# A change to a kernel

A Trainium2 kernel in raw Bass. Each change is traced through the code before it is run; then its result is given, and at the end why.

## The inputs

From the reference program:

~~~python
kernel_name = 'mk_hybrid_d1_jaxref_r8_54b01c'
~~~

The reference program's inputs, by name, type and shape:

~~~text
L0_attn_a_x: float32 [16, 256, 128]
L0_attn_a_Wq: float32 [128, 128]
L0_attn_a_bq: float32 [128]
L0_attn_a_Wk: float32 [128, 128]
L0_attn_a_bk: float32 [128]
L0_attn_a_Wv: float32 [128, 128]
L0_attn_a_bv: float32 [128]
L0_attn_a_Wo: float32 [128, 128]
L0_attn_a_bo: float32 [128]
L0_attn_b_w_attn: float32 [128, 384]
L0_attn_b_b_attn: float32 [384]
L0_attn_b_w_proj: float32 [128, 128]
L0_attn_b_b_proj: float32 [128]
L0_ffn_w_gate: int32 [384, 128]
L0_ffn_w_up: int32 [384, 128]
L0_ffn_w_down: int32 [128, 384]
~~~

## The kernel

This version passes the check below. Parts that the changes do not touch are left out, as marked.

~~~python
from contextlib import ExitStack
import concourse.bass as bass
from concourse import mybir
import numpy as np
F32 = mybir.dt.float32
BF16 = mybir.dt.bfloat16
F32R = mybir.dt.float32r
I32 = mybir.dt.int32
ALU = mybir.AluOpType
ACT = mybir.ActivationFunctionType
AX = mybir.AxisListType
B, T, D, H = 16, 256, 128, 16
HD = D // H
P = 128
# ... lines 15 to 18 left out
SCALE = float(np.float32(1.0) / np.sqrt(np.float32(HD)))
STACKS = 4
PARTS = 3
STACK = PARTS * PARTS * HD
# ... lines 23 to 28 left out
BISECTIONS = 28
W_SCALE = float(np.float32(1.0 / 127.0))
Q = 4
SEM = 16
ITEMS = 2 * B
# ... lines 34 to 39 stand in the diff
WB_COLS = 898
CC = dict(ident=0, cos=128, sin=384, invk=640, seg=896)
CC_COLS = 1152
CO = dict(mask=0, maskT=128, key_rows=256, query_rows=512)
CO_COLS = 768
ONCE = dict(set_v=-14, ones=-31, bulk=-22, sum_bias=20, fold_bias=22, cast_masks=24, cast_weights=40)
# ... lines 46 to 62 left out
def allocate(nc, ctx):
# ... lines 64 to 66 left out
    m.x = sb("x", [P, B * TT, D])
    m.x2 = sb("x2", [P, B * TT, D])
    m.wa = sb("wa", [P, WA_COLS])
# ... lines 70 to 74 left out
    m.cc = sb("cc", [P, CC_COLS])
# ... lines 76 to 82 left out
    m.bias = sb("out_bias", [P, 2, D])
# ... lines 84 to 107 left out
    m.ts = sb("rope_sin_terms", [P, 2, T])
    m.qk = sb("qk", [P, 2, T])
# ... lines 110 to 122 left out
    m.xb = sb("x_plus_bias", [P, TT, D])
    m.z8 = sb("top8", [P, 2, H, TT, 8])
    m.cs = sb("top8_sums", [P, H, TT, 8])
    m.excess = sb("excess", [P, B, H, TT])
# ... lines 127 to 134 left out
    m.z_rows, m.z_work = m.tc, m.ts
    m.banks = ctx.enter_context(nc.psum_tensor("banks", [P, 8, 512], F32))
    m.passed = {e.engine: ctx.enter_context(nc.semaphore(f"passed_{n}"))
                for n, e in (("sp", nc.sync), ("pool", nc.gpsimd), ("dve", nc.vector), ("act", nc.scalar), ("pe", nc.tensor))}
# ... lines 139 to 141 left out
def v_soft(v, tt, first):
    halves = v[:, tt, 0:528].rearrange("p (g x) -> p g x", g=2)[:, :, 0:256]
    return halves.rearrange("p g (e c) -> p g e c", c=32)[:, :, :, first:first + HD]
def v_plain(v, tt):
    groups = v[:, tt, 0:V_ROW].rearrange("p (g x) -> p g x", g=Q)[:, :, 0:128]
    return groups.rearrange("p g (i c) -> p g i c", c=32)[:, :, :, 0:HD]
def is_soft(n):
    return n < B
def wait(eng, s, value):
    if value > 0:
        eng.wait_ge(s, value)
# ... lines 153 to 176 stand in the diff
    if n == ITEMS - 1 and what in EARLIER_LAST:
        nearer = 19 if what == "fxT" else 21
    if n == ITEMS - 2 and what in LATER_LAST_BUT_ONE:
        nearer = 14 if what == "hid0" else 5
    at = AT[what] if is_soft(n) else PLAIN.get(what, AT[what])
    return 16 * n + at - nearer
TURNS = {what: {turn(n, what): n for n in range(ITEMS)} for what in AT}
def due(step, what):
    return TURNS[what].get(step)
def spare_products(step):
    if step in SPARE:
        return SPARE[step]
    return SPARE_SCORES if 0 <= step < SPARE_END and not any(dense_uses(step)) else 0
DENSE_USES = ("q", "k", "v", "fxT", "shift", "gu0", "gu1", "gu2", "xT", "down", "proj")
DENSE_BANKS = (5, 6, 7)
# ... lines 192 to 204 stand in the diff
        eng.sem_inc(m.passed[eng.engine], 1)
    elif value > 0:
        eng.wait_ge(s, value)
class Programs:
    pass
def general_programs(nc, ctx, m, io):
    def sem(name):
        return ctx.enter_context(nc.semaphore(f"g_{name}"))
# ... lines 213 to 221 left out
    q_split = sem("q_split")
    k_split = sem("k_split")
# ... lines 224 to 275 left out
    def sp_program(sp):
        def batch(b):
            wait_apart(m, sp, q_split, b + 1)
            wait_apart(m, sp, k_split, b + 1)
# ... lines 280 to 286 left out
            for rep in range(PARTS):
                rows = slice(rep * PARTS * HD, (rep + 1) * PARTS * HD)
                sp.dma_start(qs[rows, :, :], q_rows[rep * HD:(rep + PARTS) * HD]).then_inc(stack_loaded, SEM)
                sp.dma_start(ks[rows, :, :], k_rows[0:PARTS * HD]).then_inc(stack_loaded, SEM)
            wait_apart(m, sp, dense_free, used(b, "shift") + 1)
# ... lines 292 to 295 left out
        sp.wait_ge(stored, B * SEM)
    def pool_program(pool):
        def split(b, which):
            step, done, store, each = ((q_step, q_split, q_stored, 2 * SEM), (k_step, k_split, k_stored, SEM))[which]
            qk = m.qk[:, which, :]
            wait_apart(m, pool, dense_free, used(b, "q") + 1)
            wait_apart(m, pool, store, b * each)
            pool.tensor_copy(m.parts[:, 0, which, :], qk).then_inc(step, 1)
            wait_apart(m, pool, step, b * 3 + 1)
            pool.tensor_tensor(qk, qk, m.parts[:, 0, which, :], ALU.subtract).then_inc(step, 1)
            wait_apart(m, pool, step, b * 3 + 2)
            pool.tensor_copy(m.parts[:, 1, which, :], qk).then_inc(step, 1)
            wait_apart(m, pool, step, b * 3 + 3)
            pool.tensor_tensor(m.parts[:, 2, which, :], qk, m.parts[:, 1, which, :], ALU.subtract).then_inc(done, 1)
        def batch(b):
            wait_apart(m, pool, var_ready, b * TT + TT)
            pool.tensor_scalar(m.a_ve[:, :], m.a_mv[:, :, 1], EPS, None, ALU.add).then_inc(eps_added, 1)
# ... lines 313 to 332 left out
            pool.tensor_scalar(m.f_ve[:, :], m.f_mv[:, :, 1], EPS, None, ALU.add).then_inc(f_eps, 1)
# ... lines 334 to 336 left out
    def dve_program(dve):
        def bisect_head(b, h):
            wait_apart(m, dve, scores_ready, b * H + (h + 1))
            bank = score_banks[:, h % 2, :]
# ... lines 341 to 383 left out
            dve.tensor_scalar(m.nm[:, 0, h, :], m.z_sum[:, :], -1.0, None, ALU.mult).then_inc(reduced, 1)
        def batch(b):
# ... lines 386 to 391 left out
            for tt in range(TT):
                dve.tensor_scalar(m.a_xhat[:, tt, :], tile(m.x, b, tt), m.a_mv[:, tt, 0:1], m.a_rstd[:, tt:tt + 1],
                                  ALU.subtract, ALU.mult).then_inc(xhat_ready, 1)
            wait_apart(m, dve, dense_full, used(b, "q") + 1)
            dve.tensor_scalar(m.qk[:, 0, :], dense[:, 0:T], w[:, at["bq"]:at["bq"] + 1], SCALE, ALU.add, ALU.mult)
            dve.tensor_scalar(m.qk[:, 1, :], dense[:, T:2 * T], w[:, at["bk"]:at["bk"] + 1], None,
                              ALU.add).then_inc(dense_free, 1)
            wait_apart(m, dve, dense_full, used(b, "v") + 1)
            bv = w[:, at["bv"]:at["bv"] + D].rearrange("p (g i d) -> p g i d", g=Q, d=HD)
            for tt in range(TT):
                ins = dve.tensor_tensor(v_plain(v, tt),
# ... lines 403 to 409 left out
            dve.tensor_tensor(m.x2[:, bass.ds(b * TT, TT), :], dense[:, 0:TT * D].rearrange("p (q d) -> p q d", q=TT),
                              m.xb[:, :, :], ALU.add).then_inc(dense_free, 1)
# ... lines 412 to 418 left out
            for tt in range(TT):
                dve.tensor_scalar(m.f_xhat[:, tt, :], tile(m.x2, b, tt), m.f_mv[:, tt, 0:1], m.f_rstd[:, tt:tt + 1],
                                  ALU.subtract, ALU.mult).then_inc(f_xhat, 1)
            for c in range(NC_H):
                wait_apart(m, dve, f_gate_read, b * NC_H + (c + 1))
                dve.scalar_tensor_tensor(m.t1[:, 0, :], m.th[:, 0, :], 1.0, gate_up_bank[:, T:2 * T], ALU.add,
                                         ALU.mult).then_inc(f_times, 1)
                wait_apart(m, dve, f_times, b * NC_H + (c + 1))
                dve.tensor_tensor(m.hid[:, c, :], m.t1[:, 0, :], m.g05[:, 0, :], ALU.mult).then_inc(f_hidden, 1)
            wait_apart(m, dve, f_down, b + 1)
            dve.tensor_tensor(m.x2[:, bass.ds(b * TT, TT), :], turn_bank[:, 0:TT * D].rearrange("p (q d) -> p q d", q=TT),
                              m.x2[:, bass.ds(b * TT, TT), :], ALU.add).then_inc(f_done, 1)
        batches(dve, batch)
    def act_program(act):
        def batch(b):
            wait_apart(m, act, dense_full, used(b, "xT") + 1)
            act.copy(m.a_xT[:, :], dense[:, 0:T]).then_inc(dense_free, 1)
            wait_apart(m, act, dense_full, used(b, "shift") + 1)
# ... lines 437 to 447 left out
            for c in range(NC_H):
                wait_apart(m, act, f_gate_up, b * NC_H + (c + 1))
                act.activation(m.th[:, 0, :], gate_up_bank[:, 0:T], ACT.Tanh, scale=0.5)
                act.activation(m.g05[:, 0, :], gate_up_bank[:, 0:T], ACT.Copy, scale=0.5).then_inc(f_gate_read, 1)
        batches(act, batch)
    def pe_program(pe):
        def batch(b):
# ... lines 455 to 481 left out
            wait_apart(m, pe, dense_free, used(b, "shift"))
# ... lines 483 to 532 left out
    programs.sp = sp_program
# ... lines 534 to 538 left out
def main_phase(nc, ctx, m, io):
    def sem(name):
        return ctx.enter_context(nc.semaphore(name))
# ... lines 542 to 581 left out
    q_split = sem("q_split")
    k_split = sem("k_split")
# ... lines 584 to 600 left out
    pv_done = sem("pv_done")
    ot_ready = sem("ot_ready")
    ot_stored = sem("ot_stored")
    oc_loaded = sem("oc_loaded")
    den_loaded = sem("den_loaded")
# ... lines 606 to 611 stand in the diff
    hid_ready = sem("hid_ready")
    out_stored = sem("out_stored")
    flag_step = sem("flag_step")
    counted = sem("counted")
    main_done = sem("main_done")
    q_image = nc.dram_tensor("q_image", [5, P, T], BF16, kind="Internal").ap()
    k_image = nc.dram_tensor("k_image", [PARTS, P, T], BF16, kind="Internal").ap()
    o_image = nc.dram_tensor("o_image", [2, Q, 4, HD, T], F32, kind="Internal").ap()
# ... lines 620 to 624 left out
    ident = m.cc[:, CC["ident"]:CC["ident"] + P]
# ... lines 626 to 634 left out
    last_rows = (m.tc[:, 0, :], m.tc[:, 1, :], m.ts[:, 0, :])
    place = number_dense_uses()
    def bank(use, n):
        return m.banks[:, DENSE_BANKS[place[use, n][1]], :]
    def wait_filled(eng, use, n):
        turn, i = place[use, n]
        eng.wait_ge(full[i], turn + 1)
    def wait_freed(eng, use, n):
        turn, i = place[use, n]
        eng.wait_ge(freed[i], turn + 1)
# ... lines 645 to 649 left out
    def frees(ins, use, n):
        ins.then_inc(freed[place[use, n][1]], 1)
    def q_loads(n):
        return 3 * n + max(n - B, 0)
    def weights(n):
        return (m.wa, WA) if is_soft(n) else (m.wb, WB)
    def tiles(x, n):
        b = n % B
        return x[:, b * TT:(b + 1) * TT, :]
    def home(n):
        return m.x if is_soft(n) else m.x2
    general = general_programs(nc, ctx, m, io)
    with nc.Block() as block:
        @block.sync
        def _(sp):
            def store_q(n):
                sp.wait_ge(q_split, n + 1)
# ... lines 667 to 669 left out
                sp.dma_start(q_image[0:3].rearrange("s p t -> p s t"), m.parts[:, :, 0, :]).then_inc(q_stored, SEM)
                sp.dma_start(q_image[3:5].rearrange("s p t -> p s t"), m.parts[:, 0:2, 0, :]).then_inc(q_stored, SEM)
            def store_k(n):
                sp.wait_ge(k_split, n + 1)
                wait(sp, k_loaded, n * (3 * SEM))
# ... lines 675 to 680 stand in the diff
                wait(sp, shifted_ready, (n - STACKS + 1) * H)
                first, last, loaded = (0, H // 2, first_q_loaded) if n == 0 else (0, H, q_loaded)
                for rep in range(PARTS):
                    rows = slice(rep * PARTS * HD, (rep + 1) * PARTS * HD)
                    sp.dma_start(m.qs[r][rows, first:last, :], q_rows[rep * HD:(rep + PARTS) * HD, first:last])\
                      .then_inc(loaded, SEM)
                if not is_soft(n):
                    sp.dma_start(m.qs[r][STACK:SHIFTED, :, :], m.zero_rows[:, :]).then_inc(q_loaded, SEM)
            def load_k(n):
# ... lines 690 to 693 left out
                for rep in range(PARTS):
                    rows = slice(rep * PARTS * HD, (rep + 1) * PARTS * HD)
                    sp.dma_start(m.ks[r][rows, first:last, :], k_rows[0:PARTS * HD, first:last]).then_inc(loaded, SEM)
            def load_other_heads():
                for rep in range(PARTS):
                    rows = slice(rep * PARTS * HD, (rep + 1) * PARTS * HD)
                    sp.dma_start(m.qs[0][rows, H // 2:H, :], q_rows[rep * HD:(rep + PARTS) * HD, H // 2:H])\
                      .then_inc(q_loaded, SEM)
                for rep in range(PARTS):
                    rows = slice(rep * PARTS * HD, (rep + 1) * PARTS * HD)
                    sp.dma_start(m.ks[0][rows, H // 2:H, :], k_rows[0:PARTS * HD, H // 2:H]).then_inc(k_loaded, SEM)
            def load_shift(n):
                wait_freed(sp, "shift", n)
# ... lines 707 to 728 left out
            def load_rden(n):
                sp.wait_ge(rden_stored, (n + 1) * SEM)
                wait(sp, ocn_ready, n)
                src = r_image.rearrange("h (o t) -> h o t", o=1).broadcast_to((H, HD, T))
                sp.dma_start(m.rden[:, :], src).then_inc(rden_loaded, SEM)
            def store_x(n):
                wait_freed(sp, "down", n)
                sp.dma_start(tiles(out_d, n), tiles(m.x2, n)).then_inc(out_stored, SEM)
            sp.dma_start(m.x[:, 0:TT, :], x_d[:, 0:TT, :]).then_inc(x_loaded, SEM)
            sp.dma_start(m.cc[:, 0:CC["cos"]], io["consts"][:, 0:CC["cos"]]).then_inc(ident_loaded, SEM)
            sp.dma_start(m.wa[:, 0:WA["v"]], io["wa"][:, 0:WA["v"]]).then_inc(wqk_loaded, SEM)
            sp.dma_start(m.cc[:, CC["cos"]:CC["invk"]], io["consts"][:, CC["cos"]:CC["invk"]]).then_inc(rope_loaded, SEM)
            sp.dma_start(m.wa[:, WA["v"]:], io["wa"][:, WA["v"]:]).then_inc(wvo_loaded, SEM)
            sp.dma_start(m.x[:, TT:NEAR * TT, :], x_d[:, TT:NEAR * TT, :]).then_inc(x_near_loaded, SEM)
            for step in range(FIRST_STEP, LAST_STEP):
                if step == ONCE["ones"]:
# ... lines 745 to 750 stand in the diff
                    store_out(n)
                if (n := due(step, "store_q")) is not None:
                    store_q(n)
                if (n := due(step, "store_k")) is not None:
                    store_k(n)
                if (n := due(step, "load_q")) is not None:
                    load_q(n)
                if (n := due(step, "load_out")) is not None and is_soft(n):
                    load_out(n)
                if (n := due(step, "load_k")) is not None:
                    load_k(n)
                    if n == 0:
                        load_other_heads()
                if (n := due(step, "store_rden")) is not None and is_soft(n):
                    store_rden(n)
                if (n := due(step, "load_rden")) is not None and is_soft(n):
                    load_rden(n)
                if (n := due(step, "store_x")) is not None and not is_soft(n):
                    store_x(n)
            sp.wait_ge(flag_step, 3)
            redo = sp.value_load(m.redo[0:1, 0:1], min_val=0, max_val=1)
            sp.wait_ge(out_stored, B * SEM)
# ... lines 773 to 776 left out
        def _(pool):
            def rstd_a(n):
                pool.wait_ge(a_var, n * TT + TT)
                pool.tensor_scalar(m.a_neg[:, :], m.a_mv[:, :, 0], -1.0, None, ALU.mult).then_inc(a_rstd, 1)
# ... lines 781 to 784 left out
                pool.tensor_tensor(m.a_bias[:, :], m.a_neg[:, :], m.a_rstd[:, :], ALU.mult).then_inc(a_bias, 1)
            def rstd_f(n):
                pool.wait_ge(f_var, n * TT + TT)
                pool.tensor_scalar(m.f_neg[:, :], m.f_mv[:, :, 0], -1.0, None, ALU.mult).then_inc(f_rstd, 1)
# ... lines 789 to 791 left out
                pool.wait_ge(f_rstd, 2 * n + 2)
                pool.tensor_tensor(m.f_bias[:, :], m.f_neg[:, :], m.f_rstd[:, :], ALU.mult).then_inc(f_bias, 1)
            def split(n, which):
                step, done, stored, each = ((q_step, q_split, q_stored, 2 * SEM), (k_step, k_split, k_stored, SEM))[which]
# ... lines 796 to 802 stand in the diff
                    pool.wait_ge(step, base)
                wait(pool, stored, n * each)
                pool.tensor_copy(high, qk).then_inc(step, 1)
                pool.wait_ge(step, base + 1)
                pool.tensor_tensor(qk, qk, high, ALU.subtract).then_inc(step, 1)
                pool.wait_ge(step, base + 2)
                pool.tensor_copy(middle, qk).then_inc(step, 1)
                pool.wait_ge(step, base + 3)
                pool.tensor_tensor(low, qk, middle, ALU.subtract).then_inc(done, 1)
            def split_shift(n):
                if is_soft(n):
                    pool.wait_ge(reduced, (n + 1) * H)
                else:
                    pool.wait_ge(tau_step, (n - B) * 3 + 3)
                if n > 0:
                    wait_filled(pool, "shift", n - 1)
# ... lines 819 to 827 left out
            def note_excess(n):
                pool.wait_ge(tau_step, (n - B) * 3 + 3)
                pool.tensor_tensor(m.excess[:, n - B, :, :], m.z8[:, n % 2, :, :, 7], m.nm[:, n % STACKS, :, :], ALU.add)\
                    .then_inc(excess_ready, 1)
            def add_bias(n):
# ... lines 833 to 836 left out
                kind = 0 if is_soft(n) else 1
                for tt in range(TT):
                    pool.tensor_tensor(m.xb[:, tt, :], tiles(m.x, n)[:, tt, :], m.bias[:, kind, :], ALU.add)\
                        .then_inc(xb_ready, 1)
            def normalise(n):
# ... lines 842 to 845 left out
                pool.tensor_tensor(m.ocn[:, :], m.oc[:, :], m.rden[:, :], ALU.mult).then_inc(ocn_ready, 1)
            def hidden(n, c):
                wait_freed(pool, f"gu{c}", n)
                if n > 0:
                    wait_filled(pool, "down", n - 1)
                k = (n * NC_H + c) % 3
                pool.tensor_tensor(m.hid[:, c, :], m.t1[:, k, :], m.g05[:, k, :], ALU.mult).then_inc(hid_ready, 1)
# ... lines 853 to 868 left out
            for step in range(FIRST_STEP, LAST_STEP):
# ... lines 870 to 893 left out
                if (n := due(step, "v")) is not None and B <= n < B + STACKS:
# ... lines 895 to 901 left out
        def _(dve):
            def stats_a(n):
# ... lines 904 to 907 left out
                elif is_soft(n):
                    dve.wait_ge(x_rest_loaded[x_piece(n)], SEM)
                else:
                    wait_freed(dve, "down", n - B)
                for tt in range(TT):
                    dve.bn_stats(m.a_stats[:, tt, :], tiles(m.x, n)[:, tt, :]).then_inc(a_stats, 1)
            def aggregate_a(n):
# ... lines 915 to 919 left out
                dve.tensor_scalar(m.a_ve[:, :], m.a_mv[:, :, 1], EPS, None, ALU.add).then_inc(a_eps, 1)
# ... lines 921 to 924 left out
            def aggregate_f(n):
# ... lines 926 to 930 left out
                dve.tensor_scalar(m.f_ve[:, :], m.f_mv[:, :, 1], EPS, None, ALU.add).then_inc(f_eps, 1)
            def rope_cos(n, which, use):
                wait(dve, (q_split, k_split)[which], n)
                if n == 0:
                    dve.wait_ge(rope_loaded, SEM)
                    dve.wait_ge(wqk_loaded, SEM)
                wait_filled(dve, use, n)
# ... lines 938 to 943 stand in the diff
                frees(dve.scalar_tensor_tensor(m.ts[:, which, :], bank(use, n)[:, T:2 * T], m.wa[:, bias:bias + 1],
                                               m.cc[:, CC["sin"]:CC["sin"] + T], ALU.add, ALU.mult), use, n)
            def split_first_k():
                qk = m.qk[:, 1, :]
                high, middle, low = (m.parts[:, s, 1, :] for s in range(PARTS))
                wait_freed(dve, "k", 0)
                dve.tensor_tensor(qk, m.tc[:, 1, :], m.ts[:, 1, :], ALU.add).then_inc(k_step, 1)
                dve.wait_ge(k_step, 1)
                dve.tensor_copy(high, qk).then_inc(k_step, 1)
                dve.wait_ge(k_step, 2)
                dve.tensor_tensor(qk, qk, high, ALU.subtract).then_inc(k_step, 1)
                dve.wait_ge(k_step, 3)
                dve.tensor_copy(middle, qk).then_inc(k_step, 1)
                dve.wait_ge(k_step, 4)
                dve.tensor_tensor(low, qk, middle, ALU.subtract).then_inc(k_split, 1)
            def reduce_head(n, h):
                dve.wait_ge(scores_ready, n * H + (h + 1))
                scores = score_banks[:, h % 2, :]
                if is_soft(n):
                    dve.tensor_reduce(m.nm[:, n % STACKS, h, :], scores.rearrange("p (q k) -> p q k", q=TT), AX.X,
                                      ALU.max, negate=True).then_inc(reduced, 1)
                else:
                    if h == 0:
                        wait(dve, excess_ready, n - B - 1)
# ... lines 968 to 975 left out
            def last_hidden(n, c):
                wait_freed(dve, f"gu{c}", n)
                k = (n * NC_H + c) % 3
                dve.scalar_tensor_tensor(last_rows[c], bank(f"gu{c}", n)[:, 0:T], 0.5 * W_SCALE * W_SCALE, m.t1[:, k, :],
                                         ALU.mult, ALU.mult).then_inc(last_hid_ready, 1)
            def tau(n):
                b = n - B
# ... lines 983 to 986 left out
                dve.tensor_tensor_scan(cs, m.cc[:, CC["seg"]:CC["seg"] + 256], z, 0.0, ALU.mult,
                                       ALU.add).then_inc(tau_step, 1)
                dve.wait_ge(tau_step, b * 3 + 1)
                dve.scalar_tensor_tensor(cs, cs, -1.0, m.cc[:, CC["invk"]:CC["invk"] + 256], ALU.add,
                                         ALU.mult).then_inc(tau_step, 1)
# ... lines 992 to 1009 left out
            def up_times(n, c):
# ... lines 1011 to 1014 left out
                frees(dve.scalar_tensor_tensor(m.t1[:, turn % 3, :], m.th[:, turn % 3, :], 1.0, bank(use, n)[:, T:2 * T],
                                               ALU.add, ALU.mult), use, n)
            def residual_f(n):
                wait_filled(dve, "down", n)
                x = tiles(home(n), n)
                frees(dve.tensor_tensor(x, bank("down", n)[:, 0:TT * D].rearrange("p (q d) -> p q d", q=TT), x, ALU.add),
                      "down", n)
            def cast_masks():
# ... lines 1023 to 1026 left out
                dve.tensor_scalar(m.bq_scaled[:, :], m.wb[:, WB["bq"]:WB["bq"] + 1], SCALE, None,
                                  ALU.mult).then_inc(bq_ready, 1)
            def cast_weights():
                for which, name in enumerate(("key_rows", "query_rows")):
                    dve.tensor_copy(m.mask_rows[:, which, :], m.co[0:MASK_ROWS, CO[name]:CO[name] + T])\
# ... lines 1032 to 1034 left out
                dve.tensor_scalar(m.wf[:, :], m.wf_int[:, :], W_SCALE, None, ALU.mult).then_inc(dequantised, 1)
            def fold_bias():
                dve.wait_ge(bias_summed, 1)
                dve.tensor_tensor(m.bias[:, 0, :], out_bank[:, 0:D], m.wa[:, WA["bo"]:WA["bo"] + D],
                                  ALU.add).then_inc(bias_ready, 1)
                dve.tensor_tensor(m.bias[:, 1, :], out_bank[:, D:2 * D], m.wb[:, WB["bo"]:WB["bo"] + D],
                                  ALU.add).then_inc(bias_ready, 1)
            for step in range(FIRST_STEP, LAST_STEP):
# ... lines 1043 to 1054 left out
                if (n := due(step, "residual")) is not None:
                    residual(n)
                if (n := due(step, "f_bn")) is not None:
                    stats_f(n)
                if (n := due(step, "f_aggr")) is not None:
# ... lines 1060 to 1072 stand in the diff
                if (n := due(step, "invert")) is not None and is_soft(n):
                    invert(n)
                if (n := due(step, "a_bn")) is not None:
                    stats_a(n)
                if (n := due(step, "a_aggr")) is not None:
# ... lines 1078 to 1085 left out
                if (n := due(step, "f_residual")) is not None:
# ... lines 1087 to 1090 left out
                if step == FLAG["found"]:
                    dve.wait_ge(excess_ready, B)
# ... lines 1093 to 1104 left out
        def _(act):
            def take_xT(n):
# ... lines 1107 to 1109 left out
                frees(act.copy(m.a_xT[:, :], bank("xT", n)[:, 0:T]), "xT", n)
            def take_qk(n):
                wait(act, q_split, n)
                wait(act, k_split, n)
                if n == B:
                    act.wait_ge(bq_ready, 1)
                wait_filled(act, "q", n)
# ... lines 1117 to 1122 stand in the diff
                    wait_filled(act, "xT", n - 1)
                for tt in range(TT):
                    act.activation(m.a_xhat[:, tt, :], tiles(m.x, n)[:, tt, :], ACT.Identity, bias=m.a_bias[:, tt:tt + 1],
                                   scale=m.a_rstd[:, tt:tt + 1]).then_inc(a_xhat, 1)
            def norm_f(n):
# ... lines 1128 to 1130 left out
                for tt in range(TT):
                    act.activation(m.f_xhat[:, tt, :], tiles(home(n), n)[:, tt, :], ACT.Identity, bias=m.f_bias[:, tt:tt + 1],
                                   scale=m.f_rstd[:, tt:tt + 1]).then_inc(f_xhat, 1)
            def take_v(n):
# ... lines 1135 to 1137 left out
                if B <= n < B + STACKS:
                    act.wait_ge(v_cleared, n - B + 1)
                wait_filled(act, "v", n)
                v = m.v[n % STACKS]
                for tt in range(TT):
                    src = bank("v", n)[:, tt * D:(tt + 1) * D]
                    if is_soft(n):
                        ins = act.copy(v_soft(v, tt, 0), src.rearrange("p (g e d) -> p g e d", g=2, d=HD))
                    else:
                        ins = act.copy(v_plain(v, tt), src.rearrange("p (g i d) -> p g i d", g=Q, d=HD))
                frees(ins, "v", n)
            def take_shift(n):
                wait(act, shift_rows, n * SEM)
                wait_filled(act, "shift", n)
                rows = bank("shift", n)[0:PARTS * H, :].bitcast(BF16)
                frees(act.copy(m.nmT[:, :], rows[:, 0:T]), "shift", n)
            def probs(n, j):
# ... lines 1155 to 1157 left out
                size = 2 * T if is_soft(n) else T + P
                act.activation(m.pt[:, (n * Q + g) % GROUPS, i, 0:size], shifted_bank(n, j)[:, 0:size],
                               ACT.Exp if is_soft(n) else ACT.Relu,
                               scale=SCALE if is_soft(n) else 1.0).then_inc(probs_ready, 1)
            def take_out(n):
                act.wait_ge(pv_done, n * Q + Q)
                if is_soft(n):
                    wait(act, ot_stored, n * (2 * SEM))
                    act.copy(m.ot[:, :, :], out_bank.rearrange("p (g t) -> p g t", g=2)).then_inc(ot_ready, 1)
                else:
                    if n >= B + 2:
                        wait_filled(act, "proj", n - 2)
                    act.copy(m.ob[:, n % 2, :], out_bank[:, 0:T]).then_inc(ot_ready, 1)
            def take_fxT(n):
# ... lines 1172 to 1174 left out
                act.copy(m.f_high[:, :], bank("fxT", n)[:, 0:T]).then_inc(f_high, 1)
            def gate(n, c):
# ... lines 1177 to 1179 left out
                src = bank(f"gu{c}", n)[:, 0:T]
                ins = act.activation(m.th[:, turn % 3, :], src, ACT.Tanh, scale=0.5 * W_SCALE)
                if n < ITEMS - 1:
                    ins = act.activation(m.g05[:, turn % 3, :], src, ACT.Copy, scale=0.5 * W_SCALE * W_SCALE)
                ins.then_inc(gate_read, 1)
            def load_mask_rows(r, which):
                stack = (m.ks, m.qs)[which][r]
                act.wait_ge(mask_rows_cast, 2)
                for first, end in MASK_PIECES:
                    rows = m.mask_rows[first:end, which, :].rearrange("c (o t) -> c o t", o=1)
                    act.dma_start(stack[SHIFTED + first:SHIFTED + end, :, :], rows.broadcast_to((end - first, H, T)))\
                      .then_inc(mask_rows_loaded, SEM)
            def load_weights():
                act.dma_start(m.wb[:, :], io["wb"]).then_inc(wb_loaded, SEM)
                act.dma_start(m.cc[:, CC["invk"]:], io["consts"][:, CC["invk"]:CC_COLS]).then_inc(masks_loaded, SEM)
                act.dma_start(m.co[:, :], io["consts"][:, CC_COLS:]).then_inc(masks_loaded, SEM)
                act.dma_start(m.wf_int[:, :], io["wf"]).then_inc(wf_loaded, SEM)
            for step in range(FIRST_STEP, LAST_STEP):
# ... lines 1198 to 1203 left out
                n, j = divmod(step - 5 * H, H)
                if 0 <= n < 2 * STACKS and j == 13:
                    load_mask_rows(*divmod(n, 2))
                if (n := due(step, "take_out")) is not None:
# ... lines 1208 to 1213 stand in the diff
                    take_fxT(n)
                if (n := due(step, "shift")) is not None:
                    take_shift(n)
                if (n := due(step, "xT")) is not None:
# ... lines 1218 to 1221 left out
                if (n := due(step, "a_norm")) is not None:
# ... lines 1223 to 1234 left out
        def _(pe):
            def transpose_x(n):
# ... lines 1237 to 1240 left out
                for tt in range(TT):
                    ins = pe.transpose(bank("xT", n)[:, tt * P:(tt + 1) * P], m.a_xhat[:, tt, :], ident)
                fills(ins, "xT", n)
            def project(n, use):
                w, at = weights(n)
                if n == 0:
                    pe.wait_ge(wqk_loaded, SEM)
                if n == B:
                    pe.wait_ge(wb_loaded, SEM)
# ... lines 1250 to 1256 stand in the diff
                fills(ins, use, n)
            def project_v(n):
                w, at = weights(n)
                if n == 0:
                    pe.wait_ge(wvo_loaded, SEM)
                wait_for_turn(pe, "v", n)
                for tt in range(TT):
                    ins = pe.matmul(bank("v", n)[:, tt * D:(tt + 1) * D], m.a_xT[:, tt * P:(tt + 1) * P],
                                    w[:, at["v"]:at["v"] + D], start=True, stop=True)
                fills(ins, "v", n)
            def transpose_shift(n):
                pe.wait_ge(shift_split, n + 1)
                wait_for_turn(pe, "shift", n)
                rows = bank("shift", n).bitcast(BF16)
# ... lines 1271 to 1273 left out
                fills(ins, "shift", n)
            def project_out(n):
                w, at = weights(n)
                if is_soft(n):
# ... lines 1278 to 1280 left out
                src = m.ocn if is_soft(n) else m.ob[:, n % 2, :]
                wait_for_turn(pe, "proj", n)
                for tt in range(TT):
                    ins = pe.matmul(bank("proj", n)[:, tt * D:(tt + 1) * D], src[:, tt * P:(tt + 1) * P],
                                    w[:, at["o"]:at["o"] + D], start=True, stop=True)
                fills(ins, "proj", n)
            def transpose_fx(n):
                pe.wait_ge(f_xhat, n * TT + TT)
                wait_for_turn(pe, "fxT", n)
                for tt in range(TT):
                    ins = pe.transpose(bank("fxT", n)[:, tt * P:(tt + 1) * P], m.f_xhat[:, tt, :], ident)
                fills(ins, "fxT", n)
            def gate_and_up(n, c):
# ... lines 1294 to 1299 left out
                for at, w in ((0, gate_w), (T, up_w)):
                    out = bank(use, n)[:, at:at + T]
# ... lines 1302 to 1304 left out
            def down(n):
# ... lines 1306 to 1308 left out
                wait_for_turn(pe, "down", n)
# ... lines 1310 to 1314 left out
            def last_down(n):
                wait_for_turn(pe, "down", n)
# ... lines 1317 to 1417 left out
            for step in range(FIRST_STEP, LAST_STEP):
# ... lines 1419 to 1425 left out
                for use, n in dense_uses(step):
# ... lines 1427 to 1438 left out
                    elif use == "down" and n < ITEMS - 1:
                        down(n)
                    elif use == "down":
# ... lines 1442 to 1450 left out
                if 0 <= n < B and g % Q == 0:
# ... lines 1452 to 1455 left out
                if B <= n < ITEMS and g % (2 * Q) == 0:
# ... lines 1457 to 1472 left out
def causal_rows():
    f32 = np.float32
    keys, queries = np.zeros((MASK_ROWS, P), f32), np.zeros((MASK_ROWS, P), f32)
    for row in range(MASK_ROWS):
        first = REST + 2 * row
        keys[row, first], keys[row, first + 1] = f32(2.0 ** -43), f32(2.0 ** 43)
# ... lines 1479 to 1484 stand in the diff
    once = c[:, CC_COLS:]
    c[:, CC["ident"]:CC["ident"] + P] = np.eye(P, dtype=f32)
    inv = f32(1.0) / f32(10000.0) ** (np.arange(0, HD, 2, dtype=f32) / f32(HD))
    freqs = np.arange(T, dtype=f32)[:, None] * inv[None, :]
# ... lines 1489 to 1496 stand in the diff
    c[:, CC["invk"]:CC["invk"] + 256] = np.tile(f32(1.0) / np.arange(1, 9, dtype=f32), 32)
    key_rows, query_rows = causal_rows()
    once[0:MASK_ROWS, CO["key_rows"]:CO["key_rows"] + T] = np.tile(key_rows, TT)
    once[0:MASK_ROWS, CO["query_rows"]:CO["query_rows"] + T] = np.tile(query_rows, TT)
    c[:, CC["seg"]:CC["seg"] + 256] = np.tile(np.arange(8) > 0, 32)
    return c
def kernel(**inputs):
    import concourse.bacc as _bacc
# ... lines 1505 to 1511 stand in the diff
        return np.broadcast_to(v, (P, D))
# ... lines 1513 to 1521 stand in the diff
        wat[:, 0:D][:, dm], wat[:, D:2 * D][:, dm], wat[:, 2 * D:], a["L0_attn_b_w_proj"][plain_rows],
        bat[0:D][dm, None], bat[D:2 * D][dm, None], spread(bat[2 * D:]), columns(bat[2 * D:][plain_rows]),
        spread(a["L0_attn_b_b_proj"])], axis=1)
    wf = np.concatenate([
        a["L0_ffn_w_gate"].T, a["L0_ffn_w_up"].T,
        a["L0_ffn_w_down"].T.reshape(NC_H, P, D).transpose(1, 0, 2).reshape(P, HIDDEN)], axis=1)
    arrays = {"x": a["L0_attn_a_x"], "wa": wa, "wb": wb, "wf": wf, "consts": shape_constants()}
    arrays = {n: np.ascontiguousarray(v) for n, v in arrays.items()}
# ... lines 1530 to 1532 left out
    io["out"] = nc.dram_tensor("out_0", (B, T, D), F32, kind="ExternalOutput").ap()
# ... lines 1534 to 1536 left out
~~~

## The check

Each version is built for the chip and then run in the instruction-level simulator with its race detector on. The run must end, and the outputs must be finite and agree with the reference within bounds. A version can fail by a data race, a semaphore race, a deadlock, NaN or inf, wrong values, a read of memory that it has not written, or a refusal by the build. The simulator fills memory that was never written with NaN and refuses most reads of bytes that still belong to an earlier tile. The race detector takes semaphore waits and drains, with what follows from them, as order. Queue order serves between TensorE's matmuls and transposes, except in the row-tile case below; on another engine it does not order a compute instruction's write after an earlier compute instruction's read, whatever the distance. It also counts as data races, when nothing orders them, two engines on one PSUM bank and 32-partition quadrant, reads included; two matmuls from different row tiles of one tiling mode into one bank and quadrant; and two Pool instructions in which different Q7 cores both read or both write the same 16 partitions, the cores being counted from each operand's start partition. A wait on an engine's compute instruction covers its earlier compute instructions. Most reads of SBUF or PSUM bytes last written under another tensor's name are refused, padding included.

## Change 1, to the kernel above

~~~diff
--- before.py
+++ after.py
@@ -34,6 +34,7 @@
 V_ROW = 544
 NEAR = 3
 GROUPS = 3
+TURNED_BY_PE = 2
 WA = dict(q=0, qs=128, k=256, ks=384, bq=512, bqs=513, bk=514, bks=515, v=516, o=644, bvc=772, bo=900)
 WA_COLS = 1028
 WB = dict(q=0, k=128, v=256, o=384, bq=512, bk=513, bv=514, bvc=642, bo=770)
@@ -153,24 +154,28 @@
 FIRST_STEP = -32
 LAST_STEP = 16 * (ITEMS - 1) + 96
 AT = dict(a_bn=-29, a_aggr=-28, a_rstd=-27, a_norm=-24, xT=-23, q=-21, k=-18, v=-17,
-          cos_q=-21, sin_q=-21, cos_k=-18, sin_k=-18, take_v=-13,
-          split_q=-18, split_k=-16, store_q=-15, store_k=-12, load_q=-12, load_k=-8,
+          cos_q=-20, sin_q=-21, cos_k=-20, sin_k=-18, take_v=-13, swap=-20,
+          split_q=-17, split_k=-15, store_q=-14, store_k=-10, load_q=-11, load_k=-7,
           tau=16, shift_split_soft=17, shift_split_plain=18, excess=20, shift=23, load_shift=24,
           pass2=30, pv=36, pv_pairs=40, take_out=49, store_out=50, load_out=53, invert=57, store_rden=57, load_rden=60,
           xb=66, normalise=65, proj=71, residual=72, f_bn=72, f_aggr=73, f_rstd=75, f_norm=76,
           fxT=78, gu0=82, gu1=84, gu2=86, up0=83, up1=84, up2=87, hid0=85, hid1=87, hid2=89,
-          down=91, f_residual=92, store_x=92)
-PLAIN = dict(a_bn=-30, a_norm=-25, v=-16, take_v=-14, store_k=-13, load_q=-13, shift_split_plain=20, shift=22,
-             load_shift=23, load_rden=61, xb=67, f_aggr=72, up1=85, hid1=89, down=92)
+          down=93, f_residual=94, store_x=92)
+PLAIN = dict(a_bn=-30, a_norm=-25, v=-16, take_v=-14, split_q=-18, split_k=-16, store_q=-15, store_k=-13, load_q=-13,
+             load_k=-8, shift_split_plain=20, shift=22,
+             load_shift=23, load_rden=61, xb=67, f_aggr=72, up1=85, hid1=89, down=92, f_residual=92)
 LATE = ("xb", "proj", "residual", "f_bn", "f_aggr", "f_rstd", "f_norm", "fxT", "gu0", "gu1", "gu2", "up0", "up1", "up2",
         "hid0", "hid1", "hid2", "down", "f_residual", "store_x")
 EARLIER_LAST = ("xb", "proj", "residual", "f_bn", "f_aggr", "f_rstd", "f_norm", "fxT")
 LATER_LAST_BUT_ONE = ("hid0", "down", "f_residual", "store_x")
 FLAG = {"found": 16 * (ITEMS - 1) + 49, "counted": 16 * (ITEMS - 1) + 54, "noted": 16 * (ITEMS - 1) + 58}
+FIRST = dict(cos_q=-21, cos_k=-18, split_q=-18, split_k=-16, store_q=-15, store_k=-12, load_q=-12, load_k=-8)
 SECOND = dict(a_bn=-17, a_aggr=-17, a_rstd=-17, a_norm=-16, xT=-15, q=-14, cos_q=-14, sin_q=-14,
               k=-13, cos_k=-13, sin_k=-13, v=-10, take_v=-9, split_q=-13, split_k=-12, store_q=-7, load_q=-5,
               store_k=-5, load_k=-2)
 def turn(n, what):
+    if n == 0 and what in FIRST:
+        return FIRST[what]
     if n == 1 and what in SECOND:
         return SECOND[what]
     nearer = min(16, 8 * (n - B + 1)) if n >= B and what in LATE else 0
@@ -192,13 +197,15 @@
 def dense_uses(step):
     for use in DENSE_USES:
         n = due(step, use)
-        if n is not None and (use != "k" or is_soft(n)):
+        if n is not None and (use != "k" or n < TURNED_BY_PE):
             yield use, n
 def number_dense_uses():
     order = [u for step in range(FIRST_STEP, LAST_STEP) for u in dense_uses(step)]
     return {u: divmod(i, len(DENSE_BANKS)) for i, u in enumerate(order)}
 def q_steps(n):
-    return 4 * min(n, B) + 3 * max(n - B, 0)
+    return 4 * min(n, TURNED_BY_PE) + 5 * max(min(n, B) - TURNED_BY_PE, 0) + 3 * max(n - B, 0)
+def is_swapped(n):
+    return TURNED_BY_PE <= n < B
 def wait_apart(m, eng, s, value):
     if not isinstance(value, int):
         eng.wait_ge(s, value)
@@ -606,6 +613,8 @@
     rden_ready = sem("rden_ready")
     rden_stored = sem("rden_stored")
     rden_loaded = sem("rden_loaded")
+    raw_ready = sem("raw_ready")
+    swapped = sem("swapped")
     ocn_ready = sem("ocn_ready")
     xb_ready = sem("xb_ready")
     gate_read = sem("gate_read")
@@ -675,6 +684,13 @@
                 if n == 1:
                     sp.wait_ge(first_k_loaded, PARTS * SEM)
                 sp.dma_start(k_image.rearrange("s p t -> p s t"), m.parts[:, :, 1, :]).then_inc(k_stored, SEM)
+            def swap_halves(n):
+                sp.wait_ge(raw_ready, n - TURNED_BY_PE + 1)
+                sp.wait_ge(q_split, n)
+                sp.wait_ge(k_split, n)
+                half = P // 2
+                sp.dma_start(m.ts[0:half, :, :], m.qk[half:P, :, :]).then_inc(swapped, SEM)
+                sp.dma_start(m.ts[half:P, :, :], m.qk[0:half, :, :]).then_inc(swapped, SEM)
             def load_q(n):
                 r = n % STACKS
                 sp.wait_ge(q_stored, (n + 1) * (2 * SEM))
@@ -745,6 +761,8 @@
                     sp.wait_ge(ones_set, 2)
                     for r in range(STACKS):
                         sp.dma_start(m.ks[r][STACK:SHIFTED, :, :], m.one_rows[:, :]).then_inc(ones_rows, SEM)
+                if (n := due(step, "swap")) is not None and is_swapped(n):
+                    swap_halves(n)
                 if (n := due(step, "load_shift")) is not None:
                     load_shift(n)
                 if (n := due(step, "store_out")) is not None and is_soft(n):
@@ -796,7 +814,13 @@
                 base = q_steps(n)
                 qk = m.qk[:, which, :]
                 high, middle, low = (m.parts[:, s, which, :] for s in range(PARTS))
-                wait_freed(pool, "k" if which and is_soft(n) else "q", n)
+                wait_freed(pool, "k" if which and n < TURNED_BY_PE else "q", n)
+                if is_swapped(n):
+                    pool.wait_ge(swapped, (n - TURNED_BY_PE + 1) * (2 * SEM))
+                    pool.tensor_tensor(m.ts[:, which, :], m.ts[:, which, :], m.cc[:, CC["sin"]:CC["sin"] + T],
+                                       ALU.mult).then_inc(step, 1)
+                    base += 1
+                    pool.wait_ge(step, base)
                 if is_soft(n):
                     pool.tensor_tensor(qk, m.tc[:, which, :], m.ts[:, which, :], ALU.add).then_inc(step, 1)
                     base += 1
@@ -938,6 +962,17 @@
                 bias = WA["b" + use]
                 dve.scalar_tensor_tensor(m.tc[:, which, :], bank(use, n)[:, 0:T], m.wa[:, bias:bias + 1],
                                          m.cc[:, CC["cos"]:CC["cos"] + T], ALU.add, ALU.mult)
+            def rope_cos_both(n):
+                dve.wait_ge(q_split, n)
+                dve.wait_ge(k_split, n)
+                wait_filled(dve, "q", n)
+                for which, name in enumerate(("bq", "bk")):
+                    if which:
+                        dve.wait_ge(raw_ready, n - TURNED_BY_PE + 1)
+                    ins = dve.scalar_tensor_tensor(m.tc[:, which, :], bank("q", n)[:, which * T:(which + 1) * T],
+                                                   m.wa[:, WA[name]:WA[name] + 1],
+                                                   m.cc[:, CC["cos"]:CC["cos"] + T], ALU.add, ALU.mult)
+                frees(ins, "q", n)
             def rope_sin(n, which, use):
                 wait_filled(dve, use, n)
                 bias = WA["b" + use + "s"]
@@ -1060,13 +1095,15 @@
                     aggregate_f(n)
                 if (n := due(step, "tau")) is not None and not is_soft(n):
                     tau(n)
-                if (n := due(step, "cos_q")) is not None and is_soft(n):
+                if (n := due(step, "cos_q")) is not None and is_swapped(n):
+                    rope_cos_both(n)
+                if (n := due(step, "cos_q")) is not None and n < TURNED_BY_PE:
                     rope_cos(n, 0, "q")
-                if (n := due(step, "sin_q")) is not None and is_soft(n):
+                if (n := due(step, "sin_q")) is not None and n < TURNED_BY_PE:
                     rope_sin(n, 0, "q")
-                if (n := due(step, "cos_k")) is not None and is_soft(n):
+                if (n := due(step, "cos_k")) is not None and n < TURNED_BY_PE:
                     rope_cos(n, 1, "k")
-                if (n := due(step, "sin_k")) is not None and is_soft(n):
+                if (n := due(step, "sin_k")) is not None and n < TURNED_BY_PE:
                     rope_sin(n, 1, "k")
                     if n == 0:
                         split_first_k()
@@ -1117,6 +1154,14 @@
                 act.activation(m.qk[:, 0, :], bank("q", n)[:, 0:T], ACT.Identity, bias=m.bq_scaled[:, :], scale=SCALE)
                 frees(act.activation(m.qk[:, 1, :], bank("q", n)[:, T:2 * T], ACT.Identity,
                                      bias=m.wb[:, WB["bk"]:WB["bk"] + 1], scale=1.0), "q", n)
+            def take_raw(n):
+                act.wait_ge(q_split, n)
+                act.wait_ge(k_split, n)
+                wait_filled(act, "q", n)
+                for which, name in enumerate(("bq", "bk")):
+                    ins = act.activation(m.qk[:, which, :], bank("q", n)[:, which * T:(which + 1) * T], ACT.Identity,
+                                         bias=m.wa[:, WA[name]:WA[name] + 1], scale=1.0)
+                ins.then_inc(raw_ready, 1)
             def norm_a(n):
                 act.wait_ge(a_bias, n + 1)
                 if n > 0:
@@ -1208,6 +1253,8 @@
                     take_out(n)
                 if (n := due(step, "q")) is not None and not is_soft(n):
                     take_qk(n)
+                if (n := due(step, "q")) is not None and is_swapped(n):
+                    take_raw(n)
                 if (n := due(step, "take_v")) is not None:
                     take_v(n)
                 if (n := due(step, "fxT")) is not None:
@@ -1250,7 +1297,7 @@
                 if use == "q":
                     wait_freed(pe, "xT", n)
                 wait_for_turn(pe, use, n)
-                names = (use, use + "s") if is_soft(n) else ("q", "k")
+                names = (use, use + "s") if n < TURNED_BY_PE else ("q", "k")
                 for i, name in enumerate(names):
                     ins = pe.matmul(bank(use, n)[:, i * T:(i + 1) * T], w[:, at[name]:at[name] + P], m.a_xT[:, :],
                                     start=True, stop=True)
@@ -1479,6 +1526,8 @@
         queries[row, 0:first] = f32(-2.0 ** 83)
         queries[row, first] = f32(-2.0 ** -3)
     return keys, queries
+def rotary_rows():
+    return np.concatenate([np.arange(0, HD, 2), np.arange(1, HD, 2)])
 def shape_constants():
     f32 = np.float32
     c = np.zeros((P, CC_COLS + CO_COLS), f32)
@@ -1489,8 +1538,9 @@
     emb = np.concatenate([freqs, freqs], axis=-1)
     cos, sin = np.cos(emb).astype(f32).T, np.sin(emb).astype(f32).T
     sign = np.where(np.arange(HD) % 2 == 0, f32(-1.0), f32(1.0))[:, None]
-    c[:, CC["cos"]:CC["cos"] + T] = np.repeat(cos, H, axis=0)
-    c[:, CC["sin"]:CC["sin"] + T] = np.repeat(sin * sign, H, axis=0)
+    order = rotary_rows()
+    c[:, CC["cos"]:CC["cos"] + T] = np.repeat(cos[order], H, axis=0)
+    c[:, CC["sin"]:CC["sin"] + T] = np.repeat((sin * sign)[order], H, axis=0)
     q, k = np.arange(P)[:, None], np.arange(P)[None, :]
     once[:, CO["mask"]:CO["mask"] + P] = np.where(k > q, f32(NEG), f32(0.0))
     once[:, CO["maskT"]:CO["maskT"] + P] = np.where(q > k, f32(NEG), f32(0.0))
@@ -1505,7 +1555,9 @@
     from concourse.bass_utils import run_bass_kernel_spmd as _run
     a = {n: np.asarray(v) for n, v in inputs.items()}
     dm = np.arange(D).reshape(H, HD).T.reshape(-1)
-    dms = np.arange(D).reshape(H, HD)[:, np.arange(HD) ^ 1].T.reshape(-1)
+    order = rotary_rows()
+    dmr = np.arange(D).reshape(H, HD)[:, order].T.reshape(-1)
+    dms = np.arange(D).reshape(H, HD)[:, order ^ 1].T.reshape(-1)
     soft_rows = np.arange(D)
     plain_rows = np.arange(D).reshape(Q, Q, HD).transpose(1, 0, 2).reshape(-1)
     def spread(v):
@@ -1513,9 +1565,9 @@
     def columns(v):
         return np.broadcast_to(v[:, None], (P, D))
     wa = np.concatenate([
-        a["L0_attn_a_Wq"].T[:, dm], a["L0_attn_a_Wq"].T[:, dms], a["L0_attn_a_Wk"].T[:, dm],
-        a["L0_attn_a_Wk"].T[:, dms], a["L0_attn_a_bq"][dm, None], a["L0_attn_a_bq"][dms, None],
-        a["L0_attn_a_bk"][dm, None], a["L0_attn_a_bk"][dms, None], a["L0_attn_a_Wv"].T, a["L0_attn_a_Wo"].T[soft_rows],
+        a["L0_attn_a_Wq"].T[:, dmr], a["L0_attn_a_Wq"].T[:, dms], a["L0_attn_a_Wk"].T[:, dmr],
+        a["L0_attn_a_Wk"].T[:, dms], a["L0_attn_a_bq"][dmr, None], a["L0_attn_a_bq"][dms, None],
+        a["L0_attn_a_bk"][dmr, None], a["L0_attn_a_bk"][dms, None], a["L0_attn_a_Wv"].T, a["L0_attn_a_Wo"].T[soft_rows],
         columns(a["L0_attn_a_bv"][soft_rows]), spread(a["L0_attn_a_bo"])], axis=1)
     wat, bat = a["L0_attn_b_w_attn"], a["L0_attn_b_b_attn"]
     wb = np.concatenate([
~~~

### Trace

1. The diff, hunk by hunk.
- `TURNED_BY_PE = 2`; items 2..15 become `is_swapped`.
- `AT`, `PLAIN` and the new `FIRST` move schedule steps and add `swap=-20`. Soft `down` becomes 93 and soft `f_residual` 94.
- `dense_uses` keeps use "k" only for n<2, which changes the rotation over banks 5, 6, 7. `q_steps` counts 5 per swapped item.
- New semaphores `raw_ready`, `swapped`.
- SP `swap_halves`: two SBUF to SBUF DMAs, `m.qk` to `m.ts`, 64 partitions each.
- Pool `split`: waits on `swapped`, multiplies `m.ts` by sin in place.
- DVE `rope_cos_both`: reads `bank("q", n)`, writes `m.tc`, frees "q".
- ACT `take_raw`: reads `bank("q", n)`, writes `m.qk`.
- PE `project`: names ("q","k") for n≥2.
- Host: `rotary_rows`, `dmr`, `dms`, reordered cos and sin.

2. The arithmetic. `order` = 0,2,4,6,1,3,5,7, so partition p holds head p%16 at dimension `order[p//16]`. The partner `order ^ 1` = 1,3,5,7,0,2,4,6 is `order` with its halves exchanged, which means partition p±64. The swap therefore puts the biased partner row in `m.ts`, the value that `qs` plus `bqs` gave before. Sin rows are `(sin * sign)[order]`. q and k share the permutation, so their dot products keep their value. Items 0 and 1 use `dmr`/`dms` with the same tables. The values agree.

3. Step counts. `q_steps(0)`=0, (1)=4, (2)=8, (3)=13, (16)=8+70=78, (17)=81. A swapped item increments `step` for multiply, add, high, subtract and middle: 5. For n=2 the waits are 9, 10, 11, 12, 13. `split_first_k` gives `k_step` 4 for item 0, in line with `q_steps(1)`=4. `raw_ready` reaches n−1 after item n: 1 at n=2, 14 at n=15.

4. Can `swapped ≥ (n−1)*32` be met by different increments? `swap_halves(n)` waits `q_split ≥ n` and `k_split ≥ n`. Both follow the two pool waits of item n−1 on (n−2)*32. The pool waits only for the full pair: 32 at n=2, 224 at n=8, 448 at n=15. No partial count is ever waited for.

5. Who reads `bank("q", n)` for a swapped item, and in what order? ACT:
- `act.activation(m.qk[:, 0, :], bank[:, 0:T] ...)`
- `act.activation(m.qk[:, 1, :], bank[:, T:2T] ...)`, with `ins.then_inc(raw_ready, 1)` on this second one.

DVE, in `rope_cos_both`:
- waits `q_split ≥ n`, `k_split ≥ n`, `wait_filled(dve, "q", n)`
- which=0: `scalar_tensor_tensor(m.tc[:, 0, :], bank[:, 0:T] ...)`
- which=1: `dve.wait_ge(raw_ready, n - TURNED_BY_PE + 1)`, then the read of `bank[:, T:2T]`.

The wait sits under `if which:`, so it guards only the second read. The first DVE read has exactly the three waits that `take_raw` has. Both engines read all 128 partitions of one 2 KiB bank: `m.banks[:, i, :]` is 512 fp32, and T:2T ends at column 512. The Trainium skill, "PSUM — Partial Sum Buffer", states that a ScalarE read and a VectorE read on one bank and quadrant collide, even at disjoint columns. The check counts such a pair as a race unless it is ordered.

6. Does an earlier DVE wait order the which=0 read after `take_raw(n)` indirectly? `take_raw(n)` sits at ACT step 16n−21, and `rope_cos_both(n)` at DVE step 16n−20. An indirect order needs a DVE wait, earlier in its program, on `take_raw(n)`'s own increment, on an ACT instruction issued after it, or on something that follows from one of these. For n=2 the steps are 11 and 12.
- ACT after `take_raw(2)` in step 11, printed: `take_v` (due n=1 at −9, n=2 at 19), `take_fxT` (78 onward), `take_shift` (23 onward), `take_xT` (n=2 at 9), `norm_a` (n=2 at 8). None is due at 11.
- `gate` starts at 82, `norm_f` at 76 and the second pass at `pass2=30`. All are far later than step 12.
- DVE in steps 11 and 12 before `cos_q`: `residual`, `stats_f`, `aggregate_f` and `tau` are not due for any item. What remains is `reduce_head`, waiting on `scores_ready` from PE.
- PE in steps 11 and 12: `project(2,"q")` at 11 waits `wait_freed(pe, "xT", 2)`, which is ACT's `take_xT(2)` at step 9, before `take_raw`. Use "k" no longer exists for n=2, and `v` comes at 15.

So at n=2 no printed chain carries `take_raw(2)` to the first DVE read. In steady state, 16n−20 = 16m+84 has no integer m (it needs 104/16), so `up1` does not fall there either. The head of the DVE loop is left out; the finding rests on the printed waits.

7. The reverse order: is the DVE read ordered before ACT's? `take_raw` waits only on `q_split`, `k_split` and `full`. The DVE read increments nothing, and the DVE's next increment comes after its `raw_ready` wait. Neither direction holds. ACT's two reads and the DVE's which=0 read on the bank of ("q", 2) are unordered, across all four quadrants, whatever the timing.

8. Freeing the bank. `frees(ins, "q", n)` is on the which=1 instruction, which follows `raw_ready` and covers the DVE's earlier read. The next PE write into that bank is thus ordered after both engines.

9. SBUF accesses around the swap.
- The DMA read of `m.qk` follows `raw_ready`.
- The pool's write of `qk` follows `swapped`, so it comes after both DMAs have read.
- The DMA write of `m.ts` follows `q_split ≥ n` and `k_split ≥ n`, which cover the pool's reads for item n−1.
- ACT's write of `m.qk` and the DVE's write of `m.tc` carry the same two waits.
- The pool reads `m.tc` after `wait_freed(pool, "q", n)`, which covers both halves.
- The pool multiply has all operands starting at partition 0 in SBUF, and `pool.wait_ge(step, base)` precedes the add.
- `m.ts` and `m.qk` are written under their own names before these reads.

10. Deadlock. SP at step 12 blocks on `raw_ready ≥ 1`, `q_split ≥ 2` and `k_split ≥ 2`. The splits of item 1 sit at −13 and −12 and need the stores of item 0 at −15 and −12, which SP has already issued. For n=8: swap at 108, and item 7's splits at 95 and 97 need item 6's stores at 82 and 86. At n=16, `take_qk` at 235 waits on item 15's splits at 223 and 225. Soft `down` at 16n+93 precedes `stats_a(n+16)` at 16n+226. The interplay of the new bank rotation with left-out PE lines cannot be traced from the printed code; no cycle shows in it.

11. Weighing. Values, counts and SBUF order close in steps 2 to 4, 8 and 9, and no space grows. The one fault shown is steps 5 to 7: the DVE's first read of the "q" bank is not ordered against ACT's reads of the same bank. It is structural and is first met at item 2. A deadlock from the moved steps is only possible and would rank behind it. The forecast is a PSUM bank conflict reported as a data race.

Verdict before the run: it fails with a data race (chance of passing: 10 in 100).

### Result

The version failed with a data race.

~~~text
PsumBankConflict: PSUM bank conflict (core 0): DVE READ(banks) and the earlier Activation READ(banks) both use PSUM bank 5, partitions 0-31, and nothing orders them: the earlier instruction is Activation instruction #21 and engine DVE is only synchronized with Activation instructions through #19.
Prior Instruction I-7723 : ACT Activation out=[dt.float32@qk_set+256:[[512, 128], [1, 256]]] in=[dt.float32@banks_set+2816:[[4096, 128], [1, 256]], dt.float32@wa_set+514:[[1028, 128], [1, 1]], 1, 0] func=ActivationFunctionType.Identity  update:S[raw_ready]++1
Current Instruction I-3348 : DVE TensorScalarPtr wait:S[dense_full0]>=4 out=[dt.float32@rope_cos_terms_set:[[512, 128], [1, 256]]] in=[dt.float32@banks_set+2560:[[4096, 128], [1, 256]], dt.float32@wa_set+512:[[1028, 128], [1, 1]], dt.float32@cc_set+128:[[1152, 128], [1, 256]]] op0=AluOpType.add reverse0=False op1=AluOpType.mult reverse1=False apply_transpose=False is_tensor_scalar_addr=False is_scalar_tensor_tensor=True is_tensor_tensor_scan=False negate_second_output=False 
~~~

## Trying a fix

Steps 5 to 7 found this: in `rope_cos_both`, the DVE read at `banks` offset 2560 waits `dense_full0` but not `raw_ready`. `take_raw` reads bank 5 too, at 2816, in Activation instruction #21; the DVE is synchronized only through #19.

~~~diff
--- before.py
+++ after.py
@@ -967,7 +967,6 @@
                 dve.wait_ge(k_split, n)
                 wait_filled(dve, "q", n)
+                dve.wait_ge(raw_ready, n - TURNED_BY_PE + 1)
                 for which, name in enumerate(("bq", "bk")):
-                    if which:
-                        dve.wait_ge(raw_ready, n - TURNED_BY_PE + 1)
                     ins = dve.scalar_tensor_tensor(m.tc[:, which, :], bank("q", n)[:, which * T:(which + 1) * T],
                                                    m.wa[:, WA[name]:WA[name] + 1],
~~~

The wait for `raw_ready` now precedes both DVE reads, and the increment sits on the second ACT read, so it covers both. The count is unchanged, and `take_raw` waits on nothing from `rope_cos_both` of the same item, so no new cycle arises. `frees` still follows both engines. What remains is a second fault that the early stop hid: a deadlock or race from the moved steps and the new bank rotation, partly in left-out lines. Chance of passing: 85 in 100.

The patched version passed the check.

The run confirms the forecast: the moved wait closes the race, and neither a deadlock nor a second race shows in the simulator; it was not run on a chip. This cures the fault, since both DVE reads now follow both ACT reads. It gives up the overlap of the DVE's first read with ACT's reads, and keeps the rest of the change. No other printed place shows the slip.

## Why change 1 failed

The rule comes from the check's text and from the Trainium skill, "PSUM — Partial Sum Buffer": two engines must not use one bank and quadrant unordered, even for reads at disjoint columns. Before the change the DVE alone read the banks of the soft "q" and "k" uses, so `rope_cos` needed no wait on ACT. By that page, overlapping reads on a chip raise `PSUM_COLLISION` and return wrong data (not run).

The trace in hindsight. Step 5 decided it, and steps 6 and 7 closed both orders; the message confirms them.

Step 6 says "no integer m (it needs 104/16)". The value 104/16 is n−m, not m; `up1` still does not fall there.

Step 6 rested on the left-out loop heads; "only synchronized with Activation instructions through #19" settles it. Step 10 rested on left-out PE lines; the patched version keeps the moved steps and passes in the simulator, so no deadlock arises there.

To carry over. When a change gives one PSUM bank a second reading engine, check that every pair of accesses by the two engines to one quadrant of that bank is ordered, in either direction, and not only accesses to the same columns. A wait placed under a condition inside a loop leaves the earlier trips unguarded.
